# A change to a kernel

A Trainium2 kernel in raw Bass. Each change is traced through the code before it is run; then its result is given, and at the end why.

## The inputs

From the reference program:

~~~python
kernel_name = 'mk_macaron_d1_jaxref_r8_1c05da'
_drawn_inputs = setup_inputs
def setup_inputs(seed: int=0):
    np.random.seed(seed)
    _w = jnp.asarray
    def _L0_attn_setup():
        import jax, jax.numpy as jnp
        import numpy as np
        LR = 0.001
        def _mlp(params, h):
            W1, b1, W2, b2 = params
            return jax.nn.silu(h @ W1 + b1) @ W2 + b2
        key = jax.random.key(seed)
        ks = jax.random.split(key, 6)
        B, S, D = (8, 256, 128)
        sc = 1.0 / np.sqrt(D)
        x = jax.random.normal(ks[0], (B, S, D), dtype=jnp.float32)
        W_Q = jax.random.normal(ks[1], (D, D), dtype=jnp.float32) * sc
        W_KV = jax.random.normal(ks[2], (D, 2 * D), dtype=jnp.float32) * sc
        W1 = jax.random.normal(ks[3], (D, D), dtype=jnp.float32) * sc
        b1 = jnp.zeros((D,), dtype=jnp.float32)
        W2 = jax.random.normal(ks[4], (D, D), dtype=jnp.float32) * sc
        b2 = jnp.zeros((D,), dtype=jnp.float32)
        return {'x': x, 'W_Q': W_Q, 'W_KV': W_KV, 'W1': W1, 'b1': b1, 'W2': W2, 'b2': b2}
    _L0_attn_in = _L0_attn_setup()
    def _L0_ffn_setup():
        import jax, jax.numpy as jnp
        import numpy as np
        TOP_K = 2
        def _mlp(x, w_fc, w_proj):
            return jnp.square(jax.nn.relu(x @ w_fc.T)) @ w_proj.T
        key = jax.random.key(seed)
        ks = jax.random.split(key, 6)
        B, S, D, E = (4, 256, 128, 8)
        d_ff = 4 * D
        x = jax.random.normal(ks[0], (B, S, D), dtype=jnp.float32)
        router_w = jax.random.normal(ks[1], (E, D), dtype=jnp.float32) * 0.02
        w_fc = jax.random.normal(ks[2], (E, d_ff, D), dtype=jnp.float32) * 0.02
        w_proj = jax.random.normal(ks[3], (E, D, d_ff), dtype=jnp.float32) * 0.02
        shared_fc = jax.random.normal(ks[4], (d_ff, D), dtype=jnp.float32) * 0.02
        shared_proj = jax.random.normal(ks[5], (D, d_ff), dtype=jnp.float32) * 0.02
        return {'x': x, 'router_w': router_w, 'w_fc': w_fc, 'w_proj': w_proj, 'shared_fc': shared_fc, 'shared_proj': shared_proj}
    _L0_ffn_in = _L0_ffn_setup()
    _d = {'L0_attn_x': _L0_attn_in['x'], 'L0_attn_W_Q': _L0_attn_in['W_Q'], 'L0_attn_W_KV': _L0_attn_in['W_KV'], 'L0_attn_W1': _L0_attn_in['W1'], 'L0_attn_b1': _L0_attn_in['b1'], 'L0_attn_W2': _L0_attn_in['W2'], 'L0_attn_b2': _L0_attn_in['b2'], 'L0_ffn_router_w': _L0_ffn_in['router_w'], 'L0_ffn_w_fc': _L0_ffn_in['w_fc'], 'L0_ffn_w_proj': _L0_ffn_in['w_proj'], 'L0_ffn_shared_fc': _L0_ffn_in['shared_fc'], 'L0_ffn_shared_proj': _L0_ffn_in['shared_proj']}
    _x0 = _d['L0_attn_x']
    _d['L0_attn_x'] = jax.random.normal(jax.random.fold_in(jax.random.key(seed), 1), (2, 1024, 128), dtype=_x0.dtype)
    del _x0
    return _d
def setup_inputs(seed=0):
    import zlib
    import numpy as np
    out = dict(_drawn_inputs(seed))
    spreads = {'L0_attn_b1': (0.0, 0.1), 'L0_attn_b2': (0.0, 0.1)}
    factors = {'L0_attn_W_KV': 4.576,
     'L0_ffn_router_w': 3.979,
     'L0_ffn_w_fc': 3.785,
     'L0_ffn_w_proj': 3.454}
    for name, (base, spread) in spreads.items():
        noise = np.random.default_rng([zlib.crc32(name.encode()), seed]).standard_normal(out[name].shape)
        drawn = base * np.exp(spread * noise) if base else spread * noise
        out[name] = jnp.asarray(drawn.astype(out[name].dtype))
    for name, factor in factors.items():
        out[name] = (out[name] * factor).astype(out[name].dtype)
    return out
~~~

## The kernel

This version passes the check below. Parts that the changes do not touch are left out, as marked.

~~~python
from contextlib import ExitStack
import concourse.bass as bass
from concourse import mybir
ALU = mybir.AluOpType
ACT = mybir.ActivationFunctionType
AX = mybir.AxisListType
F32 = mybir.dt.float32
F32R = mybir.dt.float32r
I32 = mybir.dt.int32
U32 = mybir.dt.uint32
P = 128
B = 2
S = 1024
T = B * S
STEPS = P // B
NBLK = T // P
GRP = 4
NG = NBLK // GRP
COLS = GRP * P
E = 8
# ... lines 21 to 24 left out
PAIR = 2
NPAIR = NBLK // PAIR
PCOLS = PAIR * P
# ... lines 28 to 30 left out
ITERS = 7
PASSES = PAIR * ITERS
FIRST = 3
FILL = 5 * (PASSES - 4)
TOL = 3e-5
LR = 1e-3
GRAD = LR * 2.0 / (B * P)
EPS = 1e-5
def mk_macaron(nc, x, wq, wkv, w1, b1, w2, w2t, b2, router, experts, out):
    with ExitStack() as ctx:
        def sb(name, shape, dt=F32):
            return ctx.enter_context(nc.sbuf_tensor(name, shape, dt))
# ... lines 43 to 46 left out
        bank = [psum(f"bank{i}") for i in range(8)]
        res = sb("res", [P, NBLK, P])
        ln = sb("ln", [P, NBLK, P])
        ln_t = sb("ln_t", [P, T])
        w_hi = sb("w_hi", [P, E + 1, 2, FJ * P], F32R)
        w_lo = sb("w_lo", [P, E + 1, 2, FJ * P], F32R)
        stage = sb("stage", [P, (E + 1) * 2 * FJ * P])
        router_sb = sb("router_sb", [P, E])
        wq_sb = sb("wq_sb", [P, P])
        wkv_sb = sb("wkv_sb", [P, 2 * P])
        w1_sb = sb("w1_sb", [P, P])
        w2_sb = sb("w2_sb", [P, P])
        w2t_sb = sb("w2t_sb", [P, P])
        b1_sb = sb("b1_sb", [P, 1])
        b2_sb = sb("b2_sb", [P, 1])
        ident = sb("ident", [P, P])
# ... lines 63 to 65 left out
        ones = sb("ones", [P, 64])
        stats = sb("stats", [P, NBLK, 6])
# ... lines 68 to 77 left out
        topif = sb("topif", [P, NBLK, 8])
        pick = sb("pick", [P, NBLK, E])
        comb = sb("comb", [P, NBLK, E])
        root = sb("root", [P, NBLK, E + 1])
        ln1 = sb("ln1", [P, PAIR, P])
        k_new = sb("k_new", [P, PCOLS])
# ... lines 84 to 86 left out
        xs_full = sb("xs_full", [P, 2, PCOLS])
# ... lines 88 to 91 left out
        relu_p, sq_p, hi_p, lo_p = (v[:].rearrange("p b (a n) -> p (b a) n", n=PCOLS)
# ... lines 93 to 96 left out
        unused = sb("unused", [P, 1])
        k_t, v_t = stage[:, 0:T], stage[:, T:2 * T]
        k_rows = stage[:, 2 * T:3 * T].rearrange("p (b d) -> p b d", d=P)
        kk = stage[:, 3 * T:4 * T].rearrange("p (b d) -> p b d", d=P)
        krow_now = sb("krow_now", [P, P])
        v_now = sb("v_now", [P, P])
        sg = sb("sg", [P, P])
        a_t = sb("a_t", [P, P])
# ... lines 105 to 111 stand in the diff
        ee = sb("ee", [P, P])
        slope_u = sb("slope_u", [P, P])
        slope = sb("slope", [P, P])
        gap = sb("gap", [P, 2, P])
        gap_sq = sb("gap_sq", [P, 4, P])
        norms_now = sb("norms_now", [P, 4])
        norms = sb("norms", [P, 4])
# ... lines 119 to 150 left out
        res_done = sem("res_done")
# ... lines 152 to 161 left out
        p_outT_copied = sem("p_outT_copied")
# ... lines 163 to 167 left out
        kv_mm_done = sem("kv_mm_done")
        kk_mm_done = sem("kk_mm_done")
        kk_done = sem("kk_done")
        krows_copied = sem("krows_copied")
        kcol_done = sem("kcol_done")
        kcopy_done = sem("kcopy_done")
        vcol_done = sem("vcol_done")
        kT_done = sem("kT_done")
        know_done = sem("know_done")
        vnow_done = sem("vnow_done")
# ... lines 178 to 192 left out
        erows_done = sem("erows_done")
        half_done = sem("half_done")
        slope_done = sem("slope_done")
        da_done = sem("da_done")
        d_done = sem("d_done")
        upd_done = sem("upd_done")
        params_done = sem("params_done")
        gap_done = sem("gap_done")
        gap_step = sem("gap_step")
# ... lines 202 to 221 left out
        s_params = sem("s_params")
# ... lines 223 to 233 left out
        def col(block):
            return bass.ds(block * P, P)
# ... lines 236 to 244 left out
        def norm_stats(dve, at, g):
            for b in range(g * GRP, (g + 1) * GRP):
                last = nc.vector.bn_stats(stats[:, b, :], res[:, b, :])
# ... lines 248 to 250 left out
        def norm_moments(dve, at, g, stats_there):
            dve.wait_ge(dve_step, stats_there)
            for b in range(g * GRP, (g + 1) * GRP):
                last = nc.vector.bn_aggr(mv[:, b, :], stats[:, b, :])
# ... lines 255 to 263 left out
        def route(dve, at, f):
# ... lines 265 to 276 left out
            for b in range(NBLK):
                last = nc.vector.max(top[:, b, :], probs[:, b, :])
            dve_link(dve, last, at)
            for b in range(NBLK):
                last = nc.vector.max_index(topi[:, b, :], top[:, b, :], probs[:, b, :])
# ... lines 282 to 292 left out
            for k, dst in enumerate((comb, pick)):
                last = nc.vector.tensor_tensor(dst[:], iota_e[:], topif[:, :, k:k + 1].to_broadcast(n3), ALU.is_equal)
            dve_link(dve, last, at)
            for k, dst in enumerate((comb, pick)):
                last = nc.vector.tensor_tensor(dst[:], dst[:], root_top[:, :, k:k + 1].to_broadcast(n3), ALU.mult)
# ... lines 298 to 314 left out
        def pe_route(pe, f):
            for g in range(NG + 1):
                if g < NG:
# ... lines 318 to 321 left out
                    for b in range(GRP):
                        last = nc.tensor.transpose(bank[g % 2][:, b * P:(b + 1) * P], ln[:, g * GRP + b, :], ident[:])
                    last.then_inc(lnT_done, 1)
                if g:
                    pe.wait_ge(lnT_copied, f * NG + g)
                    for b in range((g - 1) * GRP, g * GRP):
                        last = nc.tensor.matmul(bank[6][:, b * E:(b + 1) * E], ln_t[:, b * P:(b + 1) * P],
                                                router_sb[:], start=True, stop=True)
            last.then_inc(logits_done, 1)
        def pe_ffn(pe):
            with pe.Fori(0, NG) as g:
                n0 = g * NHID
                def scaled_transposes(k):
                    pe.wait_ge(xs_done, g * (E + 1) + (k + 1))
                    for b in range(GRP):
                        last = nc.tensor.transpose(bank[4][:, b * P:(b + 1) * P], xs[:, k % 2, b, :], ident[:])
# ... lines 338 to 360 left out
        def pe_out_rows(pe, u, cols=out_t[:]):
            pe.wait_ge(outT_copied, u + 2)
            pe.wait_ge(res_done, u + 1)
            for b in range(GRP):
                last = nc.tensor.transpose(bank[5][:, b * P:(b + 1) * P], cols[:, b * P:(b + 1) * P], ident[:])
            last.then_inc(out_rows_done, 1)
        def act_ffn(act, f):
# ... lines 368 to 375 left out
            with act.Fori(0, NG) as g:
                n0 = g * NHID
                def transposed(k):
                    act.wait_ge(xsT_done, g * (E + 1) + (k + 1 + 2))
                    nc.scalar.copy(xs_hi[:, k % 2, :], bank[4][:]).then_inc(xsT_hi, 1)
# ... lines 381 to 400 left out
        def fill(s):
# ... lines 402 to 404 left out
            s, slots = s - FIRST, FILL - FIRST
            return order[len(order) * s // slots:len(order) * (s + 1) // slots] if 0 <= s < slots else []
        def hidden_of(slots):
            return [m for s in slots for kind, m in fill(s) if kind == "hid"]
# ... lines 409 to 416 stand in the diff
            for s in slots:
                if s == 0:
                    scaled_transposes(0)
                for kind, m in fill(s):
                    k, j = divmod(m, FJ)
                    if kind == "hid":
                        if j == 0:
                            pe.wait_ge(p_xsT_lo, n * (E + 1) + (k + 1))
# ... lines 425 to 430 stand in the diff
                        if j == 0 and k < E:
                            scaled_transposes(k + 1)
# ... lines 433 to 438 stand in the diff
                                     lo_p[:, m % PBUFS, :], m == 0, m == NHID - 1).then_inc(p_out_mm_done, 1)
        def act_fill(act, n, slots):
            def transposed(k):
                act.wait_ge(p_xsT_done, n * (E + 1) + (k + 1 + 2))
                nc.scalar.copy(xs_full[:, k % 2, :], bank[7][:, 0:PCOLS])
                nc.scalar.copy(xs_hi[:, k % 2, 0:PCOLS], bank[7][:, 0:PCOLS]).then_inc(p_xsT_hi, 1)
# ... lines 445 to 449 left out
            if 0 in slots:
                transposed(0)
            for m in hidden_of(slots):
# ... lines 453 to 455 left out
                nc.scalar.activation(relu_p[:, m % PBUFS, :], bank[4 + m % PBANKS][:, 0:PCOLS],
# ... lines 457 to 463 left out
        def dve_fill(dve, n, slots):
            for m in hidden_of(slots):
                dve.wait_ge(p_relu_done, n * NHID + (m + 1 + PBANKS))
                dve.wait_ge(p_lo_done, n * NHID + (m + 1))
                nc.vector.tensor_tensor(sq_p[:, m % PBUFS, :], relu_p[:, m % PBUFS, :], relu_p[:, m % PBUFS, :],
                                        ALU.mult).then_inc(p_sq_done, 1)
        def pool_pair(pool, n):
            def scale(k):
                pool.wait_ge(p_xsT_done, n * (E + 1) + (k + 1 + (k == 0)))
                nc.gpsimd.tensor_tensor(xs[:, k % 2, 0:PAIR], ln[:, bass.ds(n * PAIR, PAIR), :],
                                        root[:, bass.ds(n * PAIR, PAIR), k:k + 1].to_broadcast([P, PAIR, P]),
                                        ALU.mult).then_inc(p_xs_done, 1)
            def rest_of_transposed(k):
                pool.wait_ge(p_xsT_hi, n * (E + 1) + (k + 1))
                nc.gpsimd.tensor_tensor(xs_lo[:, k % 2, 0:PCOLS], xs_full[:, k % 2, :],
                                        xs_hi[:, k % 2, 0:PCOLS].bitcast(F32), ALU.subtract).then_inc(p_xsT_lo, 1)
# ... lines 480 to 484 left out
            for m in range(NHID):
# ... lines 486 to 488 left out
                elif j == 0 and k < E:
# ... lines 490 to 493 left out
                nc.gpsimd.tensor_tensor(lo_p[:, m % PBUFS, :], sq_p[:, m % PBUFS, :],
                                        hi_p[:, m % PBUFS, :].bitcast(F32), ALU.subtract).then_inc(p_lo_done, 1)
        def act_next(act, n, part):
            cols = bass.ds(n * PCOLS, PCOLS)
            if part == "out":
                act.wait_ge(p_out_mm_done, n * NHID + (NHID + PBUFS))
                nc.scalar.mul(out_t[:, 0:PCOLS], bank[6][:, 0:PCOLS], 0.5).then_inc(p_outT_copied, 1)
            elif part == "ln":
# ... lines 502 to 513 stand in the diff
                for b in range(PAIR):
                    last = nc.tensor.transpose(bank[7][:, b * P:(b + 1) * P], out_t[:, b * P:(b + 1) * P], ident[:])
                last.then_inc(p_out_rows_done, 1)
            elif part == "ln":
                pe.wait_ge(ln1_done, n + 1)
# ... lines 519 to 540 stand in the diff
            def link(ins):
                step[0] += 1
                ins.then_inc(p_norm_step, 1)
                dve.wait_ge(p_norm_step, n * NORM_STEPS + step[0])
            step = [at.get(part, 0)]
            if part == "res":
                dve.wait_ge(p_out_rows_done, n + 1)
                rows = res[:].rearrange("p b d -> p (b d)")[:, bass.ds(n * PCOLS, PCOLS)]
                link(nc.vector.tensor_tensor(rows, rows, bank[7][:, 0:PCOLS], ALU.add))
            elif part == "stats":
                for b in range(PAIR):
                    last = nc.vector.bn_stats(stats[:, b, :], res[:, bass.ds(n * PAIR + b, 1), :]
                                              .rearrange("p a d -> p (a d)"))
                link(last)
            elif part == "aggr":
                for b in range(PAIR):
                    last = nc.vector.bn_aggr(mv[:, b, :], stats[:, b, :])
                link(last)
            elif part == "seed":
                link(nc.vector.tensor_scalar(X, mv[:, 0:PAIR, 1], EPS, None, ALU.add))
                link(nc.vector.tensor_scalar(Z.bitcast(I32), X.bitcast(I32), 1, None, ALU.logical_shift_right))
                link(nc.vector.tensor_scalar(Y.bitcast(I32), Z.bitcast(I32), -1.0, float(0x5F3759DF),
                                             ALU.mult, ALU.add))
            elif part.startswith("newton"):
                link(nc.vector.tensor_tensor(Z, X, Y, ALU.mult))
                link(nc.vector.scalar_tensor_tensor(Z, Z, -0.5, Y, ALU.mult, ALU.mult))
                link(nc.vector.scalar_tensor_tensor(Y, Z, 1.5, Y, ALU.add, ALU.mult))
            elif part == "ln":
                for b in range(PAIR):
                    last = nc.vector.tensor_scalar(ln1[:, b, :], res[:, bass.ds(n * PAIR + b, 1), :]
                                                   .rearrange("p a d -> p (a d)"), mv[:, b, 0:1], rs_y[:, b:b + 1],
# ... lines 572 to 578 stand in the diff
                nc.vector.tensor_copy(k_t[:, bass.ds(n * PCOLS, PCOLS)], k_new[:]).then_inc(kcopy_done, 1)
            elif part == "kk":
                dve.wait_ge(kk_mm_done, n + 1)
                nc.vector.scalar_tensor_tensor(
                    kk[:, bass.ds(n * PAIR, PAIR), :], bank[4][:, 0:PCOLS].rearrange("p (b d) -> p b d", d=P), 1.0,
# ... lines 584 to 589 stand in the diff
        W = 2 * FJ * P
        block = ctx.enter_context(nc.Block())
        @block.sync
        def _(sp):
            for b in range(B):
                sp.dma_start(res[b * STEPS:(b + 1) * STEPS, :, :],
# ... lines 596 to 599 left out
            for dst, src in ((wkv_sb, wkv), (wq_sb, wq)):
# ... lines 601 to 606 left out
            sp.wait_ge(res_done, 2 * NG + 1)
            for b in range(B):
                sp.dma_start(out[b].rearrange("(c t) d -> t c d", t=STEPS),
                             res[b * STEPS:(b + 1) * STEPS, :, :]).then_inc(stored, 16)
            sp.wait_ge(stored, 16 * B)
        @block.gpsimd
        def _(pool):
            nc.gpsimd.memset(ident[:], 0.0)
            nc.gpsimd.memset(nmask[:], -1.0)
# ... lines 616 to 621 stand in the diff
            nc.gpsimd.iota(iota_e[:], pattern=[[0, NBLK], [1, E]], base=0, channel_multiplier=0,
                           allow_small_or_imprecise_dtypes=True)
            nc.gpsimd.affine_select(out=ident[:], in_=ident[:], compare_op=ALU.not_equal, fill=1.0, base=0,
                                    pattern=[[-1, P]], channel_multiplier=1).then_inc(consts_made, 1)
# ... lines 626 to 634 left out
            for k in range(E + 1):
                pool.wait_ge(w_hi_done, k + 1)
                nc.gpsimd.tensor_tensor(w_lo[:, k].rearrange("p a n -> p (a n)"), stage[:, k * W:(k + 1) * W],
                                        w_hi[:, k].rearrange("p a n -> p (a n)").bitcast(F32),
                                        ALU.subtract).then_inc(w_lo_done, 1)
            pool.wait_ge(root_done, 1)
            with pool.Fori(0, NPAIR) as n:
                pool_pair(pool, n)
            pool.wait_ge(root_done, 2)
            with pool.Fori(0, NG) as g:
                def scale(k):
                    pool.wait_ge(xsT_done, g * (E + 1) + (k + 1 + (k == 0)))
                    nc.gpsimd.tensor_tensor(xs[:, k % 2], ln[:, bass.ds(g * GRP, GRP), :],
                                            root[:, bass.ds(g * GRP, GRP), k:k + 1].to_broadcast([P, GRP, P]),
                                            ALU.mult).then_inc(xs_done, 1)
                for k in range(3):
                    scale(k)
                for m in range(1, NHID, 2):
# ... lines 653 to 655 left out
                    nc.gpsimd.tensor_tensor(hid_lo[:, m % BUFS, :], sq[:, m % BUFS, :],
                                            hid_hi[:, m % BUFS, :].bitcast(F32),
                                            ALU.subtract).then_inc(lo_odd_done, 1)
# ... lines 659 to 662 left out
        def _(act):
            act.sem_inc(relu_done, BUFS)
            act.sem_inc(outT_copied, 1)
            act.sem_inc(p_relu_done, PBANKS)
            act.sem_inc(p_outT_copied, 1)
            act.sem_inc(krows_copied, 1)
            for k in range(E + 1):
                act.wait_ge(w_in[k], 16)
                nc.scalar.copy(w_hi[:, k].rearrange("p a n -> p (a n)"),
# ... lines 672 to 678 stand in the diff
                        if point == "e" and u in range(T // PCOLS):
                            act.wait_ge(q_done, u + 1)
                            nc.scalar.copy(ln_t[:, u * PCOLS:(u + 1) * PCOLS],
                                           bank[4 + u % 2][:, 0:PCOLS]).then_inc(q_copied, 1)
                        return
                    act_fill(act, n, {"a": (5 * t,), "slope": (5 * t + 1,),
                                      "e": (5 * t + 2, 5 * t + 3, 5 * t + 4)}[point])
                    for part in {(PASSES - 4, "a"): ("out",), (PASSES - 1, "a"): ("ln",),
                                 (PASSES - 1, "slope"): ("k",)}.get((t, point), ()):
# ... lines 688 to 696 stand in the diff
                        act.wait_ge(h_done, n1)
                        nc.scalar.activation(a_t[:], bank[0][:, 0:P], ACT.Silu, bias=b1_sb[:]).then_inc(a_done, 1)
                        if i == 0:
                            act.wait_ge(half_done, c + 1)
                        nc.scalar.activation(th[:], bank[0][:, 0:P], ACT.Tanh, bias=b1_half[:],
                                             scale=0.5).then_inc(th_done, 1)
# ... lines 703 to 724 stand in the diff
            act.wait_ge(flag_done, 1)
            ok = act.value_load(flag[0:1, 0:1], min_val=0, max_val=1)
            with act.If(ok == 0):
                act.wait_ge(params_in, 16 * 12)
                with act.Fori(0, NBLK) as c:
                    act.wait_ge(s_upd, c * STEPS + 1)
                    nc.scalar.copy(krow_now[:], k_rows[:, bass.ds(c, 1), :].rearrange("p a d -> p (a d)"))\
                      .then_inc(s_know, 1)
                    with act.Fori(0, STEPS) as t:
                        n1 = c * STEPS + t + 1
                        act.wait_ge(s_h, n1)
                        nc.scalar.activation(sg[:], bank[0][:, 0:P], ACT.Sigmoid, bias=b1_sb[:]).then_inc(s_sg, 1)
                        act.wait_ge(s_aT, n1)
                        nc.scalar.copy(a_rows[:], bank[5][:, 0:P]).then_inc(s_arows, 1)
                        act.wait_ge(s_slopeT, n1)
                        nc.scalar.copy(slope_rows[:], bank[7][:, 0:P]).then_inc(s_sloperows, 1)
                act.wait_ge(s_params, 5 * S + 1)
            for g in range(NG):
                act.wait_ge(qh_done, g + 1)
                nc.scalar.activation(q_hid[g], bank[g][:], ACT.Silu, bias=b1_sb[:]).then_inc(qa_done, 1)
            for g in range(NG):
# ... lines 746 to 748 left out
                nc.scalar.activation(q_out[:, g % 2, :], bank[QY_BANK[g]][:], ACT.Identity,
                                     bias=b2_sb[:]).then_inc(outT_copied, 1)
            act_ffn(act, 1)
        @block.vector
        def _(dve):
# ... lines 754 to 765 stand in the diff
                        return
# ... lines 767 to 783 stand in the diff
                        side(t, "start")
                        dve.wait_ge(a_done, n1)
                        dve.wait_ge(th_done, n1)
                        nc.vector.scalar_tensor_tensor(slope_u[:], a_t[:], 1.0, th[:], ALU.subtract,
                                                       ALU.mult).then_inc(slope_step, 1)
                        dve.wait_ge(slope_step, n1)
                        nc.vector.scalar_tensor_tensor(slope[:], slope_u[:], 1.0, a_t[:], ALU.subtract,
                                                       ALU.subtract).then_inc(slope_done, 1)
                        side(t, "y")
                        if i == 0:
                            dve.wait_ge(vnow_done, c + 1)
                        dve.wait_ge(y_done, n1)
                        nc.vector.scalar_tensor_tensor(e_t[:], bank[1][:, 0:P], GRAD, v_now[:], ALU.mult,
                                                       ALU.subtract).then_inc(e_done, 1)
                        if i < ITERS - 1:
# ... lines 799 to 830 stand in the diff
                stats_there = norm_stats(dve, at, g)
            for g in range(NG):
                norm_moments(dve, at, g, stats_there)
# ... lines 834 to 853 stand in the diff
            with dve.If(ok == 0):
                dve.wait_ge(params_in, 16 * 12)
                with dve.Fori(0, NBLK) as c:
                    with dve.Fori(0, STEPS) as t:
                        n = c * STEPS + t
                        own = rowmask[:, bass.ds(t, 1)]
                        dve.wait_ge(s_params, 5 * n + 1)
                        nc.vector.tensor_scalar(v_now[:], v_t[:, col(c)], b2_sb[:], GRAD, ALU.subtract,
                                                ALU.mult).then_inc(s_step, 1)
                        dve.wait_ge(s_step, 3 * n + 1)
                        dve.wait_ge(s_sg, n + 1)
                        silu_rest(a_t[:], bank[0][:, 0:P], b1_sb[:], sg[:]).then_inc(s_a, 1)
                        dve.wait_ge(s_y, n + 1)
                        nc.vector.scalar_tensor_tensor(e_t[:], bank[1][:, 0:P], GRAD, v_now[:], ALU.mult,
                                                       ALU.subtract).then_inc(s_e, 1)
                        dve.wait_ge(s_a, n + 1)
                        nc.vector.scalar_tensor_tensor(slope_u[:], sg[:], 1.0, a_t[:], ALU.subtract,
                                                       ALU.mult).then_inc(s_step, 1)
                        dve.wait_ge(s_step, 3 * n + 2)
                        nc.vector.tensor_tensor(slope[:], sg[:], slope_u[:], ALU.subtract).then_inc(s_slope, 1)
                        dve.wait_ge(s_eT, n + 1)
                        nc.vector.tensor_scalar(ed_rows[:, 0, 0, :], bank[6][:, 0:P], own, None,
                                                ALU.mult).then_inc(s_ed, 1)
                        dve.wait_ge(s_da, n + 1)
                        dve.wait_ge(s_sloperows, n + 1)
                        nc.vector.tensor_tensor(ed_rows[:, 1, 1, :], bank[2][:, 0:P], slope_rows[:],
                                                ALU.mult).then_inc(s_step, 1)
                        dve.wait_ge(s_step, 3 * n + 3)
                        nc.vector.tensor_scalar(ed_rows[:, 0, 1, :], ed_rows[:, 1, 1, :], own, None,
                                                ALU.mult).then_inc(s_ed, 1)
# ... lines 884 to 896 left out
            with dve.Fori(0, NG) as g:
# ... lines 898 to 909 left out
                for m in range(NHID):
# ... lines 911 to 914 left out
                    nc.vector.tensor_tensor(sq[:, m % BUFS, :], relu[:, m % BUFS, :], relu[:, m % BUFS, :],
                                            ALU.mult).then_inc(sq_done, 1)
# ... lines 917 to 922 left out
        def _(pe):
            pe.sem_inc(out_mm_done, BUFS)
            pe.sem_inc(xsT_done, 2)
            for starts_at_1 in (out_rows_done, upd_done, s_upd):
                pe.sem_inc(starts_at_1, 1)
            pe.wait_ge(consts_made, 2 + B)
            pe.wait_ge(weights_in, 16)
            pe.sem_inc(p_out_mm_done, PBUFS)
            pe.sem_inc(p_xsT_done, 2)
            def queries(u):
                if u >= 2:
                    pe.wait_ge(q_copied, u - 1)
                nc.tensor.matmul(bank[4 + u % 2][:, 0:PCOLS], wq_sb[:], ln_t[:, u * PCOLS:(u + 1) * PCOLS],
                                 start=True, stop=True).then_inc(q_done, 1)
            def scan_pair(b, n):
                def side(t, *slots):
                    if n is None:
                        if slots[0] == 3 and t - 2 in range(T // PCOLS):
# ... lines 941 to 962 stand in the diff
                            pe.wait_ge(erows_done, c * ITERS + i)
# ... lines 964 to 969 stand in the diff
                            pe.wait_ge(th_done, n1)
                            mm(bank[0], a_t[:], a_t[:]).then_inc(aa_mm_done, 1)
                        side(t, 1)
                        pe.wait_ge(arows_done, n1)
                        pe.wait_ge(slope_done, n1)
                        nc.tensor.transpose(bank[3][:, P:2 * P], slope[:], ident[:]).then_inc(slopeT_done, 1)
                        if i:
                            mm(bank[2], ee[:], a_rows[:], stop=False)
                        side(t, 2)
                        pe.wait_ge(e_done, n1)
                        mm(bank[2], e_t[:], w2t_sb[:], start=(i == 0)).then_inc(da_done, 1)
                        if i < ITERS - 1:
                            mm(bank[1], e_t[:], e_t[:]).then_inc(ee_mm_done, 1)
                        pe.wait_ge(sloperows_done, n1)
# ... lines 984 to 1013 stand in the diff
            pe.wait_ge(flag_done, 1)
            ok = pe.value_load(flag[0:1, 0:1], min_val=0, max_val=1)
            with pe.If(ok == 0):
                pe.wait_ge(params_in, 16 * 12)
                with pe.Fori(0, NBLK) as c:
                    with pe.Fori(0, STEPS) as t:
                        pe.wait_ge(s_know, c + 1)
                        n = c * STEPS + t
                        pe.wait_ge(s_params, 5 * n + 1)
                        mm(bank[0], w1_sb[:], k_t[:, col(c)]).then_inc(s_h, 1)
                        pe.wait_ge(s_a, n + 1)
                        mm(bank[1], w2_sb[:], a_t[:]).then_inc(s_y, 1)
                        nc.tensor.transpose(bank[5][:, 0:P], a_t[:], ident[:]).then_inc(s_aT, 1)
                        pe.wait_ge(s_e, n + 1)
                        mm(bank[2], e_t[:], w2t_sb[:]).then_inc(s_da, 1)
                        nc.tensor.transpose(bank[6][:, 0:P], e_t[:], ident[:]).then_inc(s_eT, 1)
                        pe.wait_ge(s_slope, n + 1)
                        nc.tensor.transpose(bank[7][:, 0:P], slope[:], ident[:]).then_inc(s_slopeT, 1)
                        pe.wait_ge(s_arows, n + 1)
                        pe.wait_ge(s_ed, 2 * n + 2)
                        mm(bank[3], a_rows[:], ed_rows[:, 0, 0, :])
                        mm(bank[4], ed_rows[:, 0, 0, :], a_rows[:])
                        nc.tensor.matmul(bank[6][:, 0:1], ed_rows[:, 0, 0, :], ones[:, 0:1], start=True, stop=True)
                        mm(bank[0], krow_now[:], ed_rows[:, 0, 1, :])
                        nc.tensor.matmul(bank[5][:, 0:1], ed_rows[:, 0, 1, :], ones[:, 0:1], start=True,
                                         stop=True).then_inc(s_upd, 1)
                pe.wait_ge(s_params, 5 * S + 1)
            pe.wait_ge(q_copied, T // PCOLS)
# ... lines 1042 to 1080 left out
~~~

## The check

Each version is built for the chip and then run in the instruction-level simulator with its race detector on. The run must end, and the outputs must be finite and agree with the reference within bounds. A version can fail by a data race, a semaphore race, a deadlock, NaN or inf, wrong values, a read of memory that it has not written, or a refusal by the build. The simulator fills memory that was never written with NaN and refuses most reads of bytes that still belong to an earlier tile.

## Change 1, to the kernel above

~~~diff
--- before.py
+++ after.py
@@ -105,7 +105,7 @@
         a_rows = sb("a_rows", [P, P])
         aa = sb("aa", [P, P])
         e_t = sb("e_t", [P, P])
-        ed_rows = sb("ed_rows", [P, 2, 2, P])
+        ed_rows = sb("ed_rows", [P, 3, 2, P])
         th = sb("th", [P, P])
         slope_rows = sb("slope_rows", [P, P])
         b1_half = sb("b1_half", [P, 1])
@@ -409,8 +409,6 @@
         def pe_fill(pe, n, slots, first=False):
             def scaled_transposes(k):
                 pe.wait_ge(p_xs_done, n * (E + 1) + (k + 1))
-                if k == 0:
-                    pe.wait_ge(krows_copied, n + 1)
                 for b in range(PAIR):
                     last = nc.tensor.transpose(bank[7][:, b * P:(b + 1) * P], xs[:, k % 2, b, :], ident[:])
                 last.then_inc(p_xsT_done, 1)
@@ -425,6 +423,8 @@
                             if first:
                                 pe.wait_ge(w_hi_done, k + 1)
                                 pe.wait_ge(w_lo_done, k + 1)
+                            if m == 0 and not first:
+                                pe.wait_ge(kk_done, n)
                         pe.wait_ge(p_relu_done, n * NHID + (m + 1))
                         split_matmul(bank[4 + m % PBANKS][:, 0:PCOLS], *weight_parts(m, 0), xs_hi[:, k % 2, 0:PCOLS],
                                      xs_lo[:, k % 2, 0:PCOLS], True, True).then_inc(p_hid_mm_done, 1)
@@ -433,6 +433,7 @@
                     else:
                         if m == 0:
                             pe.wait_ge(p_outT_copied, n + 1)
+                            pe.wait_ge(krows_copied, n + 1)
                         pe.wait_ge(p_hi_done, n * NHID + (m + 1))
                         pe.wait_ge(p_lo_done, n * NHID + (m + 1 + PBUFS))
                         split_matmul(bank[6][:, 0:PCOLS], *weight_parts(m, 1), hi_p[:, m % PBUFS, :],
@@ -502,12 +503,11 @@
                 act.wait_ge(ln1T_done, n + 1)
                 nc.scalar.copy(ln_t[:, cols], bank[7][:, 0:PCOLS]).then_inc(ln1T_copied, 1)
             elif part == "k":
-                act.wait_ge(kv_mm_done, n + 1)
+                act.wait_ge(kv_mm_done, 2 * n + 1)
                 nc.scalar.copy(k_new[:], bank[4][:, 0:PCOLS]).then_inc(kcol_done, 1)
             elif part == "k_rows":
-                act.wait_ge(kT_done, n + 1)
                 nc.scalar.copy(k_rows[:, bass.ds(n * PAIR, PAIR), :].rearrange("p b d -> p (b d)"),
-                               bank[7][:, 0:PCOLS]).then_inc(krows_copied, 1)
+                               bank[6][:, 0:PCOLS]).then_inc(krows_copied, 1)
         def pe_next(pe, n, part):
             if part == "out":
                 pe.wait_ge(p_outT_copied, n + 2)
@@ -519,22 +519,23 @@
                 for b in range(PAIR):
                     last = nc.tensor.transpose(bank[7][:, b * P:(b + 1) * P], ln1[:, b, :], ident[:])
                 last.then_inc(ln1T_done, 1)
-            elif part == "kv":
+            elif part in ("k", "v"):
                 pe.wait_ge(ln1T_copied, n + 1)
-                for part in range(2):
-                    last = nc.tensor.matmul(bank[4 + part][:, 0:PCOLS], wkv_sb[:, part * P:(part + 1) * P],
-                                            ln_t[:, bass.ds(n * PCOLS, PCOLS)], start=True, stop=True)
-                last.then_inc(kv_mm_done, 1)
+                which = "kv".index(part)
+                nc.tensor.matmul(bank[4 + which][:, 0:PCOLS], wkv_sb[:, which * P:(which + 1) * P],
+                                 ln_t[:, bass.ds(n * PCOLS, PCOLS)], start=True, stop=True).then_inc(kv_mm_done, 1)
             elif part == "kk":
+                pe.wait_ge(p_outT_copied, n + 2)
                 pe.wait_ge(kcol_done, n + 1)
                 for b in range(PAIR):
-                    last = nc.tensor.transpose(bank[7][:, b * P:(b + 1) * P], k_new[:, b * P:(b + 1) * P], ident[:])
+                    last = nc.tensor.transpose(bank[6][:, b * P:(b + 1) * P], k_new[:, b * P:(b + 1) * P], ident[:])
                 last.then_inc(kT_done, 1)
                 for b in range(PAIR):
                     last = nc.tensor.matmul(bank[4][:, b * P:(b + 1) * P], k_new[:, b * P:(b + 1) * P],
                                             k_new[:, b * P:(b + 1) * P], start=True, stop=True)
                 last.then_inc(kk_mm_done, 1)
         NORM_STEPS = 15
+        PARAMS_AHEAD = 4
         def dve_next(dve, n, part):
             X, Y, Z = rs_x[:, 0:PAIR], rs_y[:, 0:PAIR], rs_t[:, 0:PAIR]
             at = {"res": 0, "stats": 1, "aggr": 2, "seed": 3, "newton0": 6, "newton1": 9, "newton2": 12}
@@ -572,7 +573,7 @@
                                                    ALU.subtract, ALU.mult)
                 last.then_inc(ln1_done, 1)
             elif part == "v":
-                dve.wait_ge(kv_mm_done, n + 1)
+                dve.wait_ge(kv_mm_done, 2 * n + 2)
                 nc.vector.tensor_copy(v_t[:, bass.ds(n * PCOLS, PCOLS)], bank[5][:, 0:PCOLS]).then_inc(vcol_done, 1)
             elif part == "k":
                 dve.wait_ge(kcol_done, n + 1)
@@ -584,6 +585,8 @@
                     nmask[:].rearrange("p b t -> p (b t)").unsqueeze(1).to_broadcast([P, PAIR, P]),
                     ALU.add, ALU.mult).then_inc(kk_done, 1)
         QY_BANK = (4, 6, 7, 0)
+        def buf(i):
+            return 2 if i == ITERS - 1 else i % 2
         def mm(out_bank, lhs_t, rhs, start=True, stop=True):
             return nc.tensor.matmul(out_bank[:, 0:P], lhs_t, rhs, start=start, stop=stop)
         mask = nmask[:].rearrange("p b t -> p (b t)")
@@ -616,6 +619,7 @@
             nc.gpsimd.memset(rowmask[:], 0.0)
             nc.gpsimd.memset(norms[:], 0.0)
             nc.gpsimd.memset(root[:], 1.0)
+            nc.gpsimd.memset(ed_rows[:], 0.0)
             pool.sem_inc(p_lo_done, PBUFS)
             nc.gpsimd.memset(ones[:], 1.0).then_inc(consts_made, 1)
             pool.wait_ge(consts_made, 1)
@@ -672,7 +676,6 @@
                                stage[:, k * W:(k + 1) * W]).then_inc(w_hi_done, 1)
             act_ffn(act, 0)
             def scan_pair(b, n):
-                act.wait_ge(krows_copied, b + 2)
                 def side(t, point):
                     if n is None:
                         u = t - 2
@@ -688,9 +691,6 @@
                         act_next(act, n, part)
                 for q in range(PAIR):
                     c = b * PAIR + q
-                    act.wait_ge(upd_done, 5 * c + 1)
-                    nc.scalar.copy(krow_now[:], k_rows[:, bass.ds(c, 1), :].rearrange("p a d -> p (a d)"))\
-                      .then_inc(know_done, 1)
                     for i in range(ITERS):
                         n1 = c * ITERS + (i + 1)
                         t = q * ITERS + i
@@ -703,22 +703,29 @@
                         side(t, "a")
                         act.wait_ge(aT_done, n1)
                         nc.scalar.copy(a_rows[:], bank[3][:, 0:P]).then_inc(arows_done, 1)
+                        if t == 0:
+                            act.wait_ge(kT_done, b + 1)
+                        if i == 0:
+                            act.wait_ge(upd_done, 5 * c + 1)
                         act.wait_ge(slopeT_done, n1)
                         nc.scalar.copy(slope_rows[:], bank[3][:, P:2 * P]).then_inc(sloperows_done, 1)
+                        if t == 0:
+                            act_next(act, b, "k_rows")
+                        if i == 0:
+                            nc.scalar.copy(krow_now[:], k_rows[:, bass.ds(c, 1), :].rearrange("p a d -> p (a d)"))\
+                              .then_inc(know_done, 1)
                         side(t, "slope")
                         act.wait_ge(eT_done, n1)
-                        if i < 2:
-                            act.wait_ge(gap_done, c + 1)
-                        nc.scalar.copy(ed_rows[:, i % 2, 0, :], bank[3][:, 2 * P:3 * P]).then_inc(erows_done, 1)
+                        if i in (1, ITERS - 1):
+                            act.wait_ge(gap_step, 2 * c + 1 + (i > 1))
+                        nc.scalar.copy(ed_rows[:, buf(i), 0, :], bank[3][:, 2 * P:3 * P]).then_inc(erows_done, 1)
                         side(t, "e")
-                if n is not None:
-                    act_next(act, n, "k_rows")
             act_fill(act, 0, range(FILL))
-            for part in ("out", "ln", "k", "k_rows"):
+            for part in ("out", "ln", "k"):
                 act_next(act, 0, part)
-            act.wait_ge(krows_copied, 2)
             act.wait_ge(params_in, 16 * 7)
-            nc.scalar.activation(unused[:], k_rows[:, 0, 0:1], ACT.Silu)
+            act.wait_ge(kcol_done, 1)
+            nc.scalar.activation(unused[:], k_new[:, 0:1], ACT.Silu)
             with act.Fori(0, NPAIR - 1) as b:
                 scan_pair(b, b + 1)
             scan_pair(NPAIR - 1, None)
@@ -754,12 +761,36 @@
             at = [0]
             dve.sem_inc(sq_done, BUFS)
             dve.sem_inc(p_sq_done, PBUFS)
-            for starts_at_1 in (res_done, params_done, s_params, gap_done):
+            for starts_at_1 in (res_done, s_params):
                 dve.sem_inc(starts_at_1, 1)
+            dve.sem_inc(params_done, PARAMS_AHEAD)
             def update(params, signal):
                 for w, sums, count in params:
                     dve.wait_ge(upd_done if signal is params_done else s_upd, count)
                     nc.vector.tensor_tensor(w, w, sums, ALU.subtract).then_inc(signal, 1)
+            def half_bias(c):
+                dve.wait_ge(params_done, 5 * c + 1)
+                nc.vector.tensor_scalar(b1_half[:], b1_sb[:], 0.5, None, ALU.mult).then_inc(half_done, 1)
+            def targets(c):
+                dve.wait_ge(params_done, 5 * c + 3)
+                nc.vector.tensor_scalar(v_now[:], v_t[:, col(c)], b2_sb[:], GRAD, ALU.subtract,
+                                        ALU.mult).then_inc(vnow_done, 1)
+            def compare(u, parts):
+                new, old = ed_rows[:, buf(ITERS - 1)], ed_rows[:, buf(ITERS - 2)]
+                for part in parts:
+                    if part == 0:
+                        nc.vector.tensor_tensor(gap[:], new, old, ALU.subtract).then_inc(gap_step, 1)
+                    elif part < 5:
+                        k = part - 1
+                        x = (new[:, 0], new[:, 1], gap[:, 0, :], gap[:, 1, :])[k]
+                        dve.wait_ge(gap_step, 2 * u + 1)
+                        ins = nc.vector.tensor_tensor_reduce(gap_sq[:, k, :], x, x, 1.0, 0.0, ALU.mult, ALU.add,
+                                                             norms_now[:, k:k + 1])
+                        if part == 4:
+                            ins.then_inc(gap_step, 1)
+                    elif part == 5:
+                        dve.wait_ge(gap_step, 2 * u + 2)
+                        nc.vector.tensor_tensor(norms[:], norms[:], norms_now[:], ALU.add).then_inc(gap_done, 1)
             def scan_pair(b, n):
                 def side(t, point):
                     if n is None:
@@ -767,17 +798,13 @@
                     dve_fill(dve, n, {"start": (5 * t - 2, 5 * t - 1), "y": (), "d": (5 * t,),
                                       "ee": (5 * t + 1, 5 * t + 2)}[point])
                     for part in {(PASSES - 4, "ee"): ("res",), (PASSES - 3, "start"): ("stats",),
-                                 (PASSES - 3, "y"): ("aggr",), (PASSES - 3, "ee"): ("seed",),
-                                 (PASSES - 2, "start"): ("newton0",), (PASSES - 2, "y"): ("newton1",),
+                                 (PASSES - 3, "d"): ("aggr",), (PASSES - 3, "ee"): ("seed", "newton0"),
+                                 (PASSES - 2, "d"): ("newton1",),
                                  (PASSES - 2, "ee"): ("newton2", "ln"),
                                  (PASSES - 1, "ee"): ("v", "k")}.get((t, point), ()):
                         dve_next(dve, n, part)
                 for q in range(PAIR):
                     c = b * PAIR + q
-                    dve.wait_ge(params_done, 5 * c + 1)
-                    nc.vector.tensor_scalar(b1_half[:], b1_sb[:], 0.5, None, ALU.mult).then_inc(half_done, 1)
-                    nc.vector.tensor_scalar(v_now[:], v_t[:, col(c)], b2_sb[:], GRAD, ALU.subtract,
-                                            ALU.mult).then_inc(vnow_done, 1)
                     for i in range(ITERS):
                         n1 = c * ITERS + (i + 1)
                         t = q * ITERS + i
@@ -799,32 +826,32 @@
                             dve.wait_ge(aa_mm_done, c * (ITERS - 1) + (i + 1))
                             nc.vector.scalar_tensor_tensor(aa[:], bank[0][:, 0:P], 1.0, mask, ALU.add,
                                                            ALU.mult).then_inc(aa_done, 1)
+                        if t == 0:
+                            dve_next(dve, b, "kk")
                         side(t, "d")
                         dve.wait_ge(da_done, n1)
                         dve.wait_ge(sloperows_done, n1)
-                        nc.vector.scalar_tensor_tensor(ed_rows[:, i % 2, 1, :], bank[2][:, 0:P], -0.5, slope_rows[:],
+                        if i in (1, ITERS - 1):
+                            dve.wait_ge(gap_step, 2 * c + 1 + (i > 1))
+                        nc.vector.scalar_tensor_tensor(ed_rows[:, buf(i), 1, :], bank[2][:, 0:P], -0.5, slope_rows[:],
                                                        ALU.mult, ALU.mult).then_inc(d_done, 1)
                         if i < ITERS - 1:
                             dve.wait_ge(ee_mm_done, c * (ITERS - 1) + (i + 1))
                             nc.vector.tensor_tensor(ee[:], bank[1][:, 0:P], mask, ALU.mult).then_inc(ee_done, 1)
+                        if i < 6:
+                            compare(c, (i,))
                         side(t, "ee")
-                    update(((w2_sb[:], bank[3][:, 0:P], 5 * c + 3), (b2_sb[:], bank[3][:, P:P + 1], 5 * c + 3),
-                            (w2t_sb[:], bank[1][:, 0:P], 5 * c + 4), (w1_sb[:], bank[0][:, 0:P], 5 * c + 6),
-                            (b1_sb[:], bank[0][:, P:P + 1], 5 * c + 6)), params_done)
-                    new, old = ed_rows[:, (ITERS - 1) % 2], ed_rows[:, ITERS % 2]
-                    dve.wait_ge(erows_done, (c + 1) * ITERS)
-                    dve.wait_ge(d_done, (c + 1) * ITERS)
-                    dve.wait_ge(gap_done, c + 1)
-                    nc.vector.tensor_tensor(gap[:], new, old, ALU.subtract).then_inc(gap_step, 1)
-                    dve.wait_ge(gap_step, 2 * c + 1)
-                    for k, x in enumerate((new[:, 0], new[:, 1], gap[:, 0, :], gap[:, 1, :])):
-                        last = nc.vector.tensor_tensor_reduce(gap_sq[:, k, :], x, x, 1.0, 0.0, ALU.mult, ALU.add,
-                                                              norms_now[:, k:k + 1])
-                    last.then_inc(gap_step, 1)
-                    dve.wait_ge(gap_step, 2 * c + 2)
-                    nc.vector.tensor_tensor(norms[:], norms[:], norms_now[:], ALU.add).then_inc(gap_done, 1)
-                if n is not None:
-                    dve_next(dve, n, "kk")
+                    more = n is not None or q < PAIR - 1
+                    update(((w1_sb[:], bank[0][:, 0:P], 5 * c + 3), (b1_sb[:], bank[0][:, P:P + 1], 5 * c + 3),
+                            (w2_sb[:], bank[3][:, 0:P], 5 * c + 5), (b2_sb[:], bank[3][:, P:P + 1], 5 * c + 5)),
+                           params_done)
+                    if more:
+                        half_bias(c + 1)
+                    update(((w2t_sb[:], bank[1][:, 0:P], 5 * c + 6),), params_done)
+                    if more:
+                        if q == PAIR - 1:
+                            dve.wait_ge(vcol_done, n + 1)
+                        targets(c + 1)
             dve.wait_ge(x_in, 16 * B)
             dve.wait_ge(consts_made, 2 + B)
             for g in range(NG):
@@ -834,20 +861,22 @@
             normalise(dve, at)
             route(dve, at, 0)
             dve_fill(dve, 0, range(FILL))
-            for part in ("res", "stats", "aggr", "seed", "newton0", "newton1", "newton2", "ln", "v", "k", "kk"):
+            for part in ("res", "stats", "aggr", "seed", "newton0", "newton1", "newton2", "ln", "v", "k"):
                 dve_next(dve, 0, part)
             dve.wait_ge(vcol_done, 1)
             dve.wait_ge(params_in, 16 * 7)
+            half_bias(0)
+            targets(0)
             with dve.Fori(0, NPAIR - 1) as b:
                 scan_pair(b, b + 1)
-                dve.wait_ge(vcol_done, b + 2)
             scan_pair(NPAIR - 1, None)
+            compare(NBLK, range(6))
             dve.wait_ge(total_done, 1)
             dve_link(dve, nc.vector.tensor_copy(nrm[:], bank[7][0:1, 0:4]), at)
             dve_link(dve, nc.vector.scalar_tensor_tensor(good[:], nrm[:, 0:2], TOL * TOL, nrm[:, 2:4],
                                                          ALU.mult, ALU.is_ge), at)
             dve_link(dve, nc.vector.tensor_tensor(n_good[:], good[:, 0:1], good[:, 1:2], ALU.mult), at)
-            dve.wait_ge(params_done, 5 * NBLK + 1)
+            dve.wait_ge(params_done, 5 * NBLK + PARAMS_AHEAD)
             nc.vector.tensor_copy(flag[:], n_good[:]).then_inc(flag_done, 1)
             dve.wait_ge(flag_done, 1)
             ok = dve.value_load(flag[0:1, 0:1], min_val=0, max_val=1)
@@ -941,22 +970,26 @@
                             queries(t - 2)
                         return
                     pe_fill(pe, n, [5 * t + s for s in slots])
-                    for part in {(PASSES - 4, 2): ("out",), (PASSES - 1, 0): ("ln",), (PASSES - 1, 2): ("kv",),
-                                 (PASSES - 1, 3): ("kk",)}.get((t, slots[0]), ()):
+                    for part in {(PASSES - 4, 2): ("out",), (PASSES - 1, 0): ("ln",),
+                                 (PASSES - 1, 1): ("k",)}.get((t, slots[0]), ()):
                         pe_next(pe, n, part)
                 for q in range(PAIR):
                     c = b * PAIR + q
                     for i in range(ITERS):
                         n1 = c * ITERS + (i + 1)
                         t = q * ITERS + i
-                        new, old = i % 2, (i + 1) % 2
+                        old = buf(i - 1)
                         if i == 0:
                             pe.wait_ge(params_done, 5 * c + 1)
                             mm(bank[0], w1_sb[:], k_t[:, col(c)]).then_inc(h_done, 1)
+                            if q == 0:
+                                pe_next(pe, b, "kk")
                         else:
                             pe.wait_ge(aa_done, c * (ITERS - 1) + i)
                             mm(bank[0], w1_sb[:], k_t[:, col(c)], stop=False)
                             pe.wait_ge(d_done, c * ITERS + i)
+                            if t == 1:
+                                pe.wait_ge(kk_done, b + 1)
                             mm(bank[0], ed_rows[:, old, 1, :], kk[:, bass.ds(c, 1), :].rearrange("p a d -> p (a d)"),
                                start=False).then_inc(h_done, 1)
                             pe.wait_ge(ee_done, c * (ITERS - 1) + i)
@@ -964,6 +997,8 @@
                             mm(bank[1], ed_rows[:, old, 0, :], aa[:], stop=False)
                         side(t, 0)
                         pe.wait_ge(a_done, n1)
+                        if i == 0:
+                            pe.wait_ge(params_done, 5 * c + 4)
                         mm(bank[1], w2_sb[:], a_t[:], start=(i == 0)).then_inc(y_done, 1)
                         nc.tensor.transpose(bank[3][:, 0:P], a_t[:], ident[:]).then_inc(aT_done, 1)
                         if i < ITERS - 1:
@@ -984,30 +1019,30 @@
                         nc.tensor.transpose(bank[3][:, 2 * P:3 * P], e_t[:], ident[:]).then_inc(eT_done, 1)
                         if i < ITERS - 1:
                             side(t, 3, 4)
-                    e_last, d_last = (ed_rows[:, (ITERS - 1) % 2, k, :] for k in range(2))
+                    if n is not None and q == PAIR - 1:
+                        pe_next(pe, n, "v")
+                    e_last, d_last = (ed_rows[:, buf(ITERS - 1), k, :] for k in range(2))
+                    pe.wait_ge(know_done, c + 1)
+                    pe.wait_ge(d_done, (c + 1) * ITERS)
+                    mm(bank[0], krow_now[:], d_last).then_inc(upd_done, 1)
+                    nc.tensor.matmul(bank[0][:, P:P + 1], d_last, ones[:, 0:1], start=True, stop=True)\
+                      .then_inc(upd_done, 1)
                     pe.wait_ge(erows_done, (c + 1) * ITERS)
                     mm(bank[3], a_rows[:], e_last).then_inc(upd_done, 1)
                     nc.tensor.matmul(bank[3][:, P:P + 1], e_last, ones[:, 0:1], start=True, stop=True)\
                       .then_inc(upd_done, 1)
                     mm(bank[1], e_last, a_rows[:]).then_inc(upd_done, 1)
-                    pe.wait_ge(know_done, c + 1)
-                    pe.wait_ge(d_done, (c + 1) * ITERS)
-                    mm(bank[0], krow_now[:], d_last).then_inc(upd_done, 1)
-                    nc.tensor.matmul(bank[0][:, P:P + 1], d_last, ones[:, 0:1], start=True, stop=True)\
-                      .then_inc(upd_done, 1)
                     side(q * ITERS + ITERS - 1, 3, 4)
             pe_route(pe, 0)
             pe_fill(pe, 0, range(FILL), first=True)
             pe.wait_ge(params_in, 16 * 7)
-            for part in ("out", "ln", "kv", "kk"):
+            for part in ("out", "ln", "k", "v"):
                 pe_next(pe, 0, part)
             pe.wait_ge(params_in, 16 * 7)
             with pe.Fori(0, NPAIR - 1) as b:
                 pe.wait_ge(kcopy_done, b + 1)
-                pe.wait_ge(kk_done, b + 1)
                 scan_pair(b, b + 1)
             pe.wait_ge(kcopy_done, NPAIR)
-            pe.wait_ge(kk_done, NPAIR)
             scan_pair(NPAIR - 1, None)
             pe.wait_ge(gap_done, NBLK + 1)
             nc.tensor.matmul(bank[7][0:1, 0:4], ones[:, 0:1], norms[:], start=True, stop=True).then_inc(total_done, 1)
~~~

### Trace

1. The diff, hunk by hunk.
 - `ed_rows` gets three buffers instead of two.
 - `pe_fill`: the `krows_copied` wait leaves `scaled_transposes`; a `kk_done` wait is put before hidden matmul 0 and a `krows_copied` wait before the bank 6 output matmul 0.
 - `act_next`: `k` waits for `2 * n + 1`; `k_rows` reads bank 6 and loses its `kT_done` wait.
 - `pe_next`: `kv` splits into `k` (bank 4) and `v` (bank 5); the `kk` transposes go to bank 6 behind `p_outT_copied`. `PARAMS_AHEAD = 4`.
 - `dve_next` `v` waits for `2 * n + 2`; `buf(i)` is added; Pool memsets `ed_rows`.
 - ACT `scan_pair`: the `krows_copied, b + 2` wait and the early `krow_now` copy go; `k_rows` and `krow_now` copies come after `sloperows_done` in the first iterations; `gap_step` replaces `gap_done`.
 - ACT prologue: `unused` reads `k_new` behind `kcol_done`.
 - DVE: `params_done` starts at 4, `gap_done` at 0; `half_bias`, `targets` and `compare` are added, and the updates are reordered.
 - PE: new places for `kk`, `k` and `v`, a wait `params_done, 5 * c + 4`, and the bank 0 updates first.

2. `ed_rows` slots. `buf` gives 0,1,0,1,0,1,2 for i = 0..6. PE reads `old = buf(i - 1)`: at i=1 slot 0, at i=6 slot 1, and `e_last`, `d_last` use slot 2. At block c, `compare(c, (0,))` runs in iteration 0 and reads slots 2 and 1, left by block c-1. For c=0 both hold the Pool memset, which precedes the `ones` memset with its `consts_made` increment; DVE waits `consts_made, 2 + B`. Memory is therefore written before the first read.

3. Is slot 1 or 2 overwritten before the comparison has read it? Each comparison adds two to `gap_step`, at parts 0 and 4. At i=1 both writers wait for `2 * c + 1`, and at i=6 for `2 * c + 2`. Part 0 is in iteration 0 and part 4 in iteration 4, so each wait is met by earlier DVE work. With c=15 the values are 31 and 32. No cycle is formed.

4. Does part 0 see ACT's last `erows` copy, now that the explicit wait is gone? With `upd_done` starting at 1, the five PE increments reach 5c+2 to 5c+6. The third follows `pe.wait_ge(erows_done, (c + 1) * ITERS)`. DVE's w2 update waits for 5c+5, beyond that PE wait. The chain is closed, including for the final `compare(NBLK, range(6))`.

5. `norms` across blocks: part 5 of block u reads what part 5 of u-1 wrote, with no `gap_done` wait. Between them comes `gap_step, 2 * u + 2`, raised by a later DVE instruction. The Trainium skill calls the DVE queue strict FIFO, and part 4's completion follows the older add. `gap_done` counts u=0..16, that is 17, and PE waits for `NBLK + 1` = 17.

6. `params_done`: start 4, five per block. `half_bias(c + 1)` waits for 5c+6 = 4+5c+2, after w1 and b1. `targets(c + 1)` waits for 5c+8, after w2 and b2. PE's bank 0 matmul waits for 5c+1 (previous w1, b1), and its first y matmul for 5c+4 (all five). The last value is 84 = `5 * NBLK + PARAMS_AHEAD`. All agree.

7. Bank 0 updates before the erows wait: the bank's readers in iteration 6 are Silu and Tanh; `d_done` rests on `slope`, which rests on `a_done` and `th_done`. Bank 3 is written after `erows_done`, behind ACT's reads. These are ordered.

8. Bank 6: pair b's `kk` transposes wait for `p_outT_copied, n + 2`, which with the initial 1 means the copy of pair b's output has ended. The next pair's output matmul waits for `krows_copied, n + 1` = b+2, which with the initial 1 is pair b's copy. Bank 4: hidden matmul 0 waits for `kk_done, n` = b+1, raised by DVE at t=0. The last pair's queries come after the t=1 `kk_done` wait. No collision there.

9. `kv_mm_done`: `k` then `v`, two per pair, so 2n+1 and 2n+2 match. PE issues `v` before its update matmuls, and DVE takes it at pass 13 before its update waits, so there is no cycle.

10. ACT at t=0. The new lines are, in queue order:
 `act_next(act, b, "k_rows")`, which is `nc.scalar.copy(k_rows[:, bass.ds(n * PAIR, PAIR), :]..., bank[6][:, 0:PCOLS]).then_inc(krows_copied, 1)`,
 then `nc.scalar.copy(krow_now[:], k_rows[:, bass.ds(c, 1), :]...)`.
 With b=0, q=0: the first writes blocks 0 and 1 of `k_rows`, and the second reads block 0. Does anything wait between them? The waits `kT_done`, `upd_done` and `slopeT_done` all stand before the first copy. The removed line `act.wait_ge(krows_copied, b + 2)` made ACT wait for its own write.

11. Could FIFO order on ACT close this? FIFO is the order of starting. The Trainium skill reports that a same-engine read-after-write without a semaphore reads stale data: on DVE a consecutive op reads the previous tile's tail stale, and a ScalarE accumulator used by the next op as `scale` is stale too. The kernel follows that rule on its own engine: `act.wait_ge(kcol_done, 1)` stands between ACT's `k_new` write and ACT's read of it. No other engine's event comes between the two copies, so the pair is unordered at t=0 of every pair, from b=0 to b=7. At q=1 the read of block 2b+1 is separated by whole iterations of waits and is ordered.

12. `krow_now` itself is safe against its old reader by `upd_done, 5 * c + 1`, and PE reads it after `know_done, c + 1`. So the only fault is the read of `k_rows`.

13. Weighing: counts, banks and slots close, with no cycle found. The unordered ACT write and read of `k_rows` is met on the first pass of the first pair, on every schedule, before any wrong number could reach the output comparison. The forecast is a data race in SBUF on `k_rows`.

Verdict before the run: it fails with a data race (chance of passing: 6 in 100).

### Result

The version failed with a data race.

~~~text
RaceCondition: Single-core race (core 0)
READ(stage) without proper synchronization with prior op WRITE(stage) which is Activation instruction #115, but this READ is only synchronized with Activation instructions through #113.
Prior Instruction I-1069 : ACT TensorCopy out=[dt.float32@stage_set:R[Activation_tmp_1076][[9216, 128], [1, 256]]] in=[dt.float32@bank6_set:[[512, 128], [1, 256]]]  update:S[krows_copied]++1
Current Instruction I-1078 : ACT TensorCopy out=[dt.float32@krow_now_set:[[128, 128], [1, 128]]] in=[dt.float32@stage_set:R[Activation_tmp_1076][[9216, 128], [1, 128]]]  update:S[know_done]++1
~~~

## Trying a fix

Step 10 found this fault. Prior I-1069, Activation #115, is the `k_rows` copy out of `bank6` into `stage`; current I-1078 is the `krow_now` copy. The reader's cover ends at #113. The missing wait on `krows_copied` is supplied between them: initial 1 plus copies 0 to b give `b + 2`.

~~~diff
--- before.py
+++ after.py
@@ -712,4 +712,5 @@
                         if t == 0:
                             act_next(act, b, "k_rows")
+                            act.wait_ge(krows_copied, b + 2)
                         if i == 0:
                             nc.scalar.copy(krow_now[:], k_rows[:, bass.ds(c, 1), :].rearrange("p a d -> p (a d)"))\
~~~

The wait takes the completion of the very copy that fills both blocks of the pair, so the read at t=0 is ordered, and q=1 inherits it. Its increment is queued before the wait and needs nothing after it, so no cycle arises; the last count is 9 at b=7. The counts of `params_done`, `gap_step` and `kv_mm_done` close on a recount. A second race hidden behind this early one, perhaps resting on a left-out line, is the remaining risk. Chance of passing: 86 in 100.

The patched version passed the check.

The pass confirms that the wait on `krows_copied` closes the race and that no later fault of those the check looks for was hidden behind it; the patched version was not run on a chip. The patch cures the fault and keeps the new order of the copies; of what the change removed, it puts back only the wait for ACT's own copy, at a later place. It gives up any overlap of the two copies at `t == 0`. The wait and the `krow_now` copy could also stand after `side(t, "slope")`, since PE needs `know_done` only at the block's updates.

## Why change 1 failed

A same-engine read like ACT's here needs a wait that can be met only after the earlier write has completed, or an explicit drain; queue order alone does not supply it. That queue order alone does not supply it comes from the message. Before the change, `act.wait_ge(krows_copied, b + 2)` at the head of ACT's `scan_pair` gave that order.

The Trainium skill reports measured stale same-engine reads on VectorE, and of a ScalarE accumulator output. For the two plain ScalarE copies here, harm on a chip is an inference from those cases; the run shows only the checker's finding.

The trace in hindsight. Step 10 decided it: it names the two copies, their order and the removed wait, and the message confirms that pair.

Step 11 holds. The result settles its question whether queue order suffices: the checker does not accept it.

Step 13's "on every schedule" holds for the checker's finding. The trace named no second fault, and the patched version showed none.

To carry over. When a change moves a producer copy next to its consumer on the same engine and drops the wait that stood between them, check that between the write and the read stands a wait that can be met only after the write has completed, or an explicit drain. A wait on the producer's own semaphore at the right count is the direct form; a wait on an event that is itself ordered after that completion serves as well.
